# A change to a kernel

A Trainium2 kernel in Tile for eight cores. Each change is traced through the code before it is run; then its result is given, and at the end why.

## The inputs

From the reference program:

~~~python
kernel_name = 'mk_conv_attn_hybrid_d2_conv_nchw512_r2_37b21f'
~~~

The reference program's inputs, by name, type and shape, before any split over the cores:

~~~text
x: bfloat16 [16, 256, 32, 32]
L0_conv_Wq: bfloat16 [32, 256]
L0_conv_bq: bfloat16 [32]
L0_conv_Wk: bfloat16 [32, 256]
L0_conv_bk: bfloat16 [32]
L0_conv_Wv: bfloat16 [32, 256]
L0_conv_bv: bfloat16 [32]
L0_conv_Wo: bfloat16 [256, 32]
L0_conv_bo: bfloat16 [256]
L0_conv_gamma: bfloat16 [1]
L1_attn_K1_w: bfloat16 [256, 256]
L1_attn_K1_b: bfloat16 [256]
L1_attn_Q1_w: bfloat16 [256, 256]
L1_attn_K2_w: bfloat16 [256, 256]
L1_attn_K2_b: bfloat16 [256]
L1_attn_Q2_w: bfloat16 [256, 256]
L1_attn_V_w: bfloat16 [256, 256]
L1_attn_lambda_q1: bfloat16 [8, 1]
L1_attn_lambda_k1: bfloat16 [8, 1]
L1_attn_lambda_q2: bfloat16 [8, 1]
L1_attn_lambda_k2: bfloat16 [8, 1]
L1_attn_gn_w: bfloat16 [256]
L1_attn_gn_b: bfloat16 [256]
L1_attn_out_w: bfloat16 [256, 256]
L1_attn_out_b: bfloat16 [256]
L1_ffn_router: bfloat16 [256, 8]
L1_ffn_shared_gate: bfloat16 [256, 128]
L1_ffn_shared_up: bfloat16 [256, 128]
L1_ffn_shared_down: bfloat16 [128, 256]
L1_ffn_W_gate: bfloat16 [8, 256, 128]
L1_ffn_W_up: bfloat16 [8, 256, 128]
L1_ffn_W_down: bfloat16 [8, 128, 256]
~~~

## The kernel

This version passes the check below.

~~~python
import concourse.bass as bass
from concourse import mybir
from concourse.kernels.custom_comms.operand import get_peer_info
from concourse.libnrt import PhysicalAddress
from concourse.replica_groups import logical_to_physical_core_id
BF = mybir.dt.bfloat16
F32 = mybir.dt.float32
I32 = mybir.dt.int32
AF = mybir.ActivationFunctionType
ALU = mybir.AluOpType
AX = mybir.AxisListType
NB = 2
C = 256
N = 1024
H = 8
E = 8
SCALE = 1.0 / (32.0 ** 0.5)
def input_shard_spec():
    return {"x": (("core_a", "core_b", "hbm"), None, None, None)}
def kernel(tc, ins, outs):
    nc = tc.nc
    out = outs[0]
    V, S, G, T, D = nc.vector, nc.scalar, nc.gpsimd, nc.tensor, nc.sync
    from contextlib import ExitStack
    with ExitStack() as ctx:
        ctx.enter_context(nc.allow_low_precision(reason="bf16 activations"))
        W = ctx.enter_context(tc.tile_pool(name="w", bufs=1))
        A1 = ctx.enter_context(tc.tile_pool(name="act1", bufs=1))
        A2 = ctx.enter_context(tc.tile_pool(name="act2", bufs=2))
        P = ctx.enter_context(tc.tile_pool(name="ps", bufs=1, space=bass.MemoryType.PSUM))
        body(tc, nc, ins, out, W, A1, A2, P, V, S, G, T, D)
def body(tc, nc, ins, out, W, A1, A2, P, V, S, G, T, D):
    cnt = [0]
    def nm(s):
        cnt[0] += 1
        return f"{s}{cnt[0]}"
    def wt(shape, dt=BF, name="w"):
        n = nm(name)
        return W.tile(shape, dt, name=n, tag=n)
    def psS():
        return P.tile([128, 1024], F32, name=nm("pS"), tag="S", bufs=3)
    fbank = {}
    def psF():
        if "f" not in fbank:
            fbank["f"] = P.tile([128, 512], F32, name=nm("pF"), tag="F", bufs=1)
            fbank["i"] = 0
        fbank["i"] ^= 1
        return fbank["f"][:, 256 * fbank["i"]:256 * fbank["i"] + 256]
    def psO():
        return P.tile([128, 512], F32, name=nm("pO"), tag="O", bufs=1)
    def pieces(ps_fn, start=0, width=512):
        n = 256 if ps_fn is psF else 512
        for c in range(0, width, n):
            yield ps_fn()[:, 0:n], slice(start + c, start + c + n)
    xs = ins["x"]
    x_sb = []
    wqkv = wt([96, 256])
    xt0 = wt([128, 2, N], name="x")
    xsrc = [xs[b].rearrange("(k p) h w -> p k (h w)", p=128) for b in range(NB)]
    for k in range(2):
        (D if k == 0 else nc.scalar).dma_start(out=xt0[:, k, :], in_=xsrc[0][:, k, :])
    for i, n in enumerate(("Wq", "Wk", "Wv")):
        (nc.scalar if i % 2 else D).dma_start(out=wqkv[32 * i:32 * i + 32, :], in_=ins["L0_conv_" + n][:, :])
    x_sb.append(xt0)
    def row_bcast(ap, n):
        return ap.rearrange("(o c) -> o c", o=1).to_broadcast([128, n])
    bk4 = wt([128, 1])
    nc.scalar.dma_start(out=bk4[:], in_=ins["L0_conv_bk"].rearrange("(c o z) -> c o z", o=1, z=1).to_broadcast([32, 4, 1]))
    bq_b = wt([128, 32])
    D.dma_start(out=bq_b[:], in_=row_bcast(ins["L0_conv_bq"], 32))
    wv_ext = wt([32, 257])
    D.dma_start(out=wv_ext[:, 0:256], in_=ins["L0_conv_Wv"][:, :])
    D.dma_start(out=wv_ext[:, 256:257], in_=ins["L0_conv_bv"].rearrange("(c o) -> c o", o=1))
    wo_n = wt([128, 2, 32])
    D.dma_start(out=wo_n[:], in_=ins["L0_conv_Wo"].rearrange("(m p) c -> p m c", p=128))
    gam = wt([128, 1])
    nc.scalar.dma_start(out=gam[:], in_=row_bcast(ins["L0_conv_gamma"], 1))
    bo_c = wt([128, 2])
    D.dma_start(out=bo_c[:], in_=ins["L0_conv_bo"].rearrange("(m p) -> p m", p=128))
    def col2(name):
        t = wt([128, 2])
        D.dma_start(out=t[:], in_=ins[name].rearrange("(m p) -> p m", p=128))
        return t
    wn = {}
    def load_w(n):
        t = A2.tile([128, 2, 256], BF, name="wn" + n, tag="a", bufs=6)
        D.dma_start(out=t[:], in_=ins[f"L1_attn_{n}_w"].rearrange("(m p) c -> p m c", p=128))
        wn[n] = t
    load_w("Q1")
    load_w("K1")
    kb = {"K1": col2("L1_attn_K1_b")}
    load_w("V")
    load_w("Q2")
    load_w("K2")
    kb["K2"] = col2("L1_attn_K2_b")
    load_w("out")
    lam_in = wt([128, 4, 8])
    for i, n in enumerate(("q1", "k1", "q2", "k2")):
        D.dma_start(out=lam_in[:, i, :], in_=row_bcast(ins["L1_attn_lambda_" + n].rearrange("a b -> (a b)"), 8))
    xt1 = wt([128, 2, N], name="x")
    D.dma_start(out=xt1[:], in_=xsrc[1])
    x_sb.append(xt1)
    gnw, gnb, outb = col2("L1_attn_gn_w"), col2("L1_attn_gn_b"), col2("L1_attn_out_b")
    rout = wt([128, 2, 8])
    D.dma_start(out=rout[:], in_=ins["L1_ffn_router"].rearrange("(k p) e -> p k e", p=128))
    wg = wt([128, 9, 2, 128], name="wg")
    wu = wt([128, 9, 2, 128], name="wu")
    wd = wt([128, 9, 256], name="wd")
    for t, nsh, nex in ((wg, "gate", "W_gate"), (wu, "up", "W_up")):
        D.dma_start(out=t[:, 0, :, :], in_=ins["L1_ffn_shared_" + nsh].rearrange("(k p) h -> p k h", p=128))
        D.dma_start(out=t[:, 1:9, :, :].rearrange("p e k h -> p (e k) h"), in_=ins["L1_ffn_" + nex].rearrange("e (k p) h -> p (e k) h", p=128))
    D.dma_start(out=wd[:, 0, :], in_=ins["L1_ffn_shared_down"][:, :])
    D.dma_start(out=wd[:, 1:9, :], in_=ins["L1_ffn_W_down"].rearrange("e h c -> h e c"))
    ident = wt([128, 128], name="ident")
    G.memset(ident[:], 0.0)
    G.affine_select(out=ident[:], in_=ident[:], compare_op=ALU.not_equal, fill=1.0, base=0,
                    pattern=[[-1, 128]], channel_multiplier=1)
    cen = wt([128, 2, 256], name="cen")
    V.memset(cen[:], -1.0 / 256)
    for k in range(2):
        V.tensor_scalar(cen[:, k, 128 * k:128 * k + 128], ident[:], -1.0 / 256, None, ALU.add)
    eye2 = wt([128, 2, 256], name="eye2")
    V.memset(eye2[:], 0.0)
    for k in range(2):
        V.tensor_copy(eye2[:, k, 128 * k:128 * k + 128], ident[:])
    cen32 = wt([128, 2, 256], F32, name="cen32")
    V.tensor_copy(cen32[:], cen[:])
    ones_col = wt([128, 1], name="ones_col")
    V.memset(ones_col[:], 1.0 / 256)
    grp = wt([128, 128], F32, name="grp")
    V.memset(grp[:], 0.0)
    for i in range(2):
        V.memset(grp[64 * i:64 * i + 64, 64 * i:64 * i + 64], 1.0 / 64)
    vone = []
    for b in range(NB):
        v = wt([128, 8, H, 33], name="v")
        G.memset(v[:, :, :, 32:33], 1.0)
        vone.append(v)
    pt = P.tile([128, 2048], BF, name="ptw", tag="S", bufs=3)
    wqkvT = wt([128, 2, 96], name="wqkvT")
    for k in range(2):
        T.transpose(pt[:, 128 * k:128 * k + 96], wqkv[:, 128 * k:128 * k + 128], ident[0:96, 0:96])
    V.tensor_copy(wqkvT[:], pt[:, 0:256].rearrange("p (k c) -> p k c", k=2)[:, :, 0:96])
    wkpad = wt([128, 2, 4, 128], name="wkpad")
    V.memset(wkpad[:], 0.0)
    for rr in range(4):
        V.tensor_copy(wkpad[:, :, rr, :].rearrange("p k (c r) -> p k c r", r=4)[:, :, :, rr], wqkvT[:, :, 32:64])
    woT = wt([32, 2, 128], name="woT")
    for m in range(2):
        T.transpose(pt[0:32, 1024 + 128 * m:1024 + 128 * m + 128], wo_n[:, m, :], ident[:])
    V.tensor_copy(woT[:], pt[0:32, 1024:1280].rearrange("p (m c) -> p m c", m=2))
    woTf = woT[:].rearrange("p m c -> p (m c)")
    womean = wt([32, 1], F32)
    V.tensor_reduce(womean[:], woTf, axis=AX.X, op=ALU.add)
    V.tensor_scalar(womean[:], womean[:], 1.0 / 256, None, ALU.mult)
    woTc = wt([32, 256], name="woTc")
    V.tensor_scalar(woTc[:], woTf, womean[:, 0:1], None, ALU.subtract)
    woTl = wt([32, 256], name="woTl")
    V.scalar_tensor_tensor(woTl[:], woTf, womean[:, 0:1], woTc[:], ALU.subtract, ALU.subtract)
    wv32 = wt([32, 257], F32, name="wv32")
    V.tensor_copy(wv32[:], wv_ext[:])
    wT = {}
    outTc = wt([128, 2, 256], name="outTc")
    neglam = wt([128, 8], F32)
    outb32 = wt([128, 2], F32)
    def prep():
        for n in ("Q1", "K1", "V", "Q2", "K2", "out"):
            pt = P.tile([128, 2048], BF, name="ptw" + n, tag="S", bufs=3)
            for m in range(2):
                for k in range(2):
                    T.transpose(pt[:, 256 * k + 128 * m:256 * k + 128 * m + 128], wn[n][:, m, 128 * k:128 * k + 128], ident[:])
            t = wt([128, 2, 256], name="wT" + n)
            S.copy(t[:], pt[:, 0:512].rearrange("p (k c) -> p k c", k=2))
            wT[n] = t
            yield
        wom = wt([128, 2], F32)
        V.tensor_reduce(wom[:], wT["out"][:], axis=AX.X, op=ALU.add)
        V.tensor_scalar(wom[:], wom[:], 1.0 / 256, None, ALU.mult)
        for k in range(2):
            V.tensor_scalar(outTc[:, k, :], wT["out"][:, k, :], wom[:, k:k + 1], None, ALU.subtract)
        l2 = wt([128, 2, 8], F32)
        lv = lam_in[:].rearrange("p (a b) h -> p a b h", b=2)
        V.tensor_tensor(l2[:], lv[:, :, 0, :], lv[:, :, 1, :], ALU.mult)
        S.activation(l2[:], l2[:], AF.Exp)
        V.tensor_tensor(neglam[:], l2[:, 1, :], l2[:, 0, :], ALU.subtract)
        V.tensor_scalar(neglam[:], neglam[:], -0.2, None, ALU.add)
        V.tensor_copy(outb32[:], outb[:])
        V.tensor_copy(outbc[:], center_cols(outb32, psS)[:])
        yield
    def small(shape, dt=F32, name="sm"):
        return A2.tile(shape, dt, name=nm(name), tag=name + "_" + "_".join(map(str, shape)) + str(dt), bufs=4)
    def center_cols(col32, ps_fn):
        ps = ps_fn()
        for m in range(2):
            for k in range(2):
                T.matmul(ps[:, m:m + 1], cen32[:, k, 128 * m:128 * m + 128], col32[:, k:k + 1], start=(k == 0), stop=(k == 1))
        r = small([128, 2], name="cc")
        V.tensor_copy(r[:], ps[:, 0:2])
        return r
    def rsqrt(v_in, n, eps, extra):
        v = small([128, n], name="rs")
        V.tensor_scalar(v[:], v_in, eps, None, ALU.add)
        yi = small([128, n], I32, name="rsi")
        V.tensor_scalar(yi[:], v[:].bitcast(I32), 1, None, ALU.logical_shift_right)
        V.tensor_scalar(yi[:], yi[:], -1.0, float(0x5F3759DF), ALU.mult, ALU.add)
        y = yi[:].bitcast(F32)
        for it in range(2):
            t = small([128, n], name="rst")
            V.tensor_tensor(t[:], y, y, ALU.mult)
            V.scalar_tensor_tensor(t[:], v[:], -0.5, t[:], ALU.mult, ALU.mult)
            y2 = small([128, n], name="rsy")
            V.scalar_tensor_tensor(y2[:], t[:], 1.5, y, ALU.add, ALU.mult)
            y = y2[:]
        return y
    def tmp4(name):
        return A2.tile([128, 2, N], BF, name=nm(name), tag="tmp4", bufs=3)
    def ln_apply(tcen, dst, ps_fn, out):
        fill = ps_fn is psF
        sq = tmp4("sq")
        def square(hf, m):
            sl = slice(512 * hf, 512 * hf + 512)
            if fill:
                G.tensor_tensor(sq[:, m, sl], tcen[:, m, sl], tcen[:, m, sl], ALU.mult)
            else:
                S.activation(sq[:, m, sl], tcen[:, m, sl], AF.Square)
        def inv_std(hs):
            n = 4 * len(hs)
            ps = ps_fn()
            for j in range(n):
                for k in range(2):
                    c = 512 * hs[0] + 128 * j
                    T.matmul(ps[:, j:j + 1], sq[:, k, c:c + 128], ones_col[:], start=(j == 0 and k == 0), stop=(j == n - 1 and k == 1), skip_group_check=True)
            r = rsqrt(ps[:, 0:n], n, 1e-5, None)
            hi = small([128, n], BF, name="rhi")
            V.tensor_copy(hi[:], r)
            lo = small([128, n], BF, name="rlo")
            V.tensor_tensor(lo[:], r, hi[:], ALU.subtract)
            return r, hi, lo
        def scale(hf, hi, lo, j0):
            for pb, sl in pieces(ps_fn, 512 * hf):
                n = (sl.stop - sl.start) // 128
                for j in range(n):
                    o = pb[:, 128 * j:128 * j + 128]
                    jj = sl.start // 128 - j0 + j
                    T.matmul(o, hi[:, jj:jj + 1].to_broadcast([128, 128]), ident[:], start=True, stop=False, skip_group_check=True)
                    T.matmul(o, lo[:, jj:jj + 1].to_broadcast([128, 128]), ident[:], start=False, stop=True, skip_group_check=True)
                for m in range(2):
                    V.tensor_tensor(dst[:, m, sl], tcen[:, m, sl], pb, ALU.mult)
        if fill:
            for hf in range(2):
                for m in range(2):
                    square(hf, m)
            yield 5.4
            r, hi, lo = inv_std((0, 1))
            out["r"] = [r[:, 0:4], r[:, 4:8]]
            yield 3.6
            for hf in range(2):
                scale(hf, hi, lo, 0)
                yield 1.6
        else:
            out["r"] = []
            for hf in range(2):
                for m in range(2):
                    square(hf, m)
                r, hi, lo = inv_std((hf,))
                out["r"].append(r)
                scale(hf, hi, lo, 4 * hf)
                yield
    st = [dict() for _ in range(NB)]
    def stage_l0(b, ps_fn):
        x = x_sb[b]
        pk = ps_fn()
        for rr in range(4):
            for k in range(2):
                T.matmul(pk[:, 0:256], wkpad[:, k, rr, :], x[:, k, 256 * rr:256 * rr + 256], start=(rr == 0 and k == 0), stop=(rr == 3 and k == 1))
        kt = A2.tile([128, 8, 32], F32, name=nm("kt"), tag="kt")
        V.tensor_scalar(kt[:].rearrange("p j d -> p (j d)"), pk[:, 0:256], bk4[:, 0:1], None, ALU.add)
        yield 1.3
        pq = ps_fn()
        for j in range(8):
            for k in range(2):
                lhs = x[:, k, :].rearrange("p (h j) -> p h j", j=8)[:, :, j]
                T.matmul(pq[:, 32 * j:32 * j + 32], lhs, wqkvT[:, k, 0:32], start=(k == 0), stop=(k == 1))
        qt = A2.tile([128, 8, 32], F32, name=nm("qt"), tag="qt")
        V.tensor_tensor(qt[:], pq[:, 0:256].rearrange("p (j d) -> p j d", j=8), bq_b[:].rearrange("p (o d) -> p o d", o=1).to_broadcast([128, 8, 32]), ALU.add)
        yield 1.6
        pl = ps_fn()
        for j in range(8):
            T.matmul(pl[0:32, 0:32], qt[:, j, :], kt[:, j, :], start=(j == 0), stop=(j == 7))
        nm1 = small([32, 1], name="l0m")
        V.tensor_reduce(nm1[:], pl[0:32, 0:32], axis=AX.X, op=ALU.max, negate=True)
        p = small([32, 32], name="l0p")
        sm = small([32, 1], name="l0s")
        S.activation(p[:], pl[0:32, 0:32], AF.Exp, bias=nm1[:, 0:1], accum_out=sm[:])
        V.reciprocal(sm[:], sm[:])
        a = small([32, 32], F32, name="l0a")
        V.tensor_scalar(a[:], p[:], sm[:, 0:1], None, ALU.mult)
        at = small([32, 32], F32, name="l0at")
        V.transpose(at[:], a[:])
        yield 3.5
        m1 = A2.tile([32, 257], BF, name=nm("m1"), tag="m1")
        m1l = A2.tile([32, 256], BF, name=nm("m1l"), tag="m1l")
        pm = ps_fn()
        T.matmul(pm[0:32, 0:256], at[:], wv32[:, 0:256], start=True, stop=True)
        V.tensor_scalar(m1[:, 0:256], pm[0:32, 0:256], gam[0:32, 0:1], None, ALU.mult)
        V.scalar_tensor_tensor(m1l[:], pm[0:32, 0:256], gam[0:32, 0:1], m1[:, 0:256], ALU.mult, ALU.subtract)
        pm = ps_fn()
        T.matmul(pm[0:32, 0:1], at[:], wv32[:, 256:257], start=True, stop=True)
        V.tensor_scalar(m1[:, 256:257], pm[0:32, 0:1], gam[0:32, 0:1], None, ALU.mult)
        yield 2.4
        wc = A2.tile([128, 2, 256], BF, name=nm("weffc"), tag="weffc", bufs=1)
        wcl = A2.tile([128, 2, 256], BF, name=nm("weffl"), tag="weffl", bufs=1)
        wp = A2.tile([128, 2, 256], BF, name=nm("weff"), tag="weff")
        for k in range(2):
            ks = slice(128 * k, 128 * k + 128)
            po_ = ps_fn()[:, 0:256]
            T.matmul(po_, m1[:, ks], woTc[:], start=True, stop=False)
            T.matmul(po_, m1l[:, ks], woTc[:], start=False, stop=False)
            T.matmul(po_, m1[:, ks], woTl[:], start=False, stop=False)
            T.matmul(po_, ident[:], cen[:, k, :], start=False, stop=True)
            V.tensor_copy(wc[:, k, :], po_)
            V.tensor_tensor(wcl[:, k, :], po_, wc[:, k, :], ALU.subtract)
        yield 2.0
        pb = ps_fn()
        for m in range(2):
            T.matmul(pb[:, m:m + 1], woT[:, m, :], m1[:, 256:257], start=True, stop=True)
        beff = A2.tile([128, 2], F32, name=nm("beff"), tag="beff")
        V.tensor_tensor(beff[:], pb[:, 0:2], gbo[:], ALU.add)
        pb = ps_fn()
        for m in range(2):
            T.matmul(pb[:, m:m + 1], woTc[:, 128 * m:128 * m + 128], m1[:, 256:257], start=True, stop=True)
        beffc = small([128, 2], name="beffc")
        V.tensor_tensor(beffc[:], pb[:, 0:2], gboc[:], ALU.add)
        yield 1.6
        tcn = A2.tile([128, 2, N], F32, name=nm("tcen"), tag="tcen")
        for hf in range(2):
            for m in range(2):
                ms = slice(128 * m, 128 * m + 128)
                for pc, sl in pieces(ps_fn, 512 * hf):
                    for wi, w_ in enumerate((wc, wcl)):
                        for k in range(2):
                            T.matmul(pc, w_[:, k, ms], x[:, k, sl], start=(wi == 0 and k == 0), stop=(wi == 1 and k == 1))
                    V.tensor_scalar(tcn[:, m, sl], pc, beffc[:, m:m + 1], None, ALU.add)
                    yield 0.7
        for k in range(2):
            ks = slice(128 * k, 128 * k + 128)
            pe = ps_fn()[:, 0:256]
            T.matmul(pe, m1[:, ks], woTf, start=True, stop=False)
            T.matmul(pe, ident[:], eye2[:, k, :], start=False, stop=True)
            V.tensor_copy(wp[:, k, :], pe)
        st[b].update(weff=wp, beff=beff, tcen=tcn)
        yield 1.4
    def stage_proj(b, ps_fn):
        xn = tmp4("xn")
        yield from ln_apply(st[b]["tcen"], xn, ps_fn, {})
        qk = {}
        for n in ("Q1", "K1", "Q2", "K2"):
            qk[n] = A2.tile([128, 2, N], BF, name=nm(n), tag="p" + n)
        v = vone[b]
        st[b].update(qk=qk)
        i = 0
        ps_fn = yield "ln"
        order = [("Q1", 0, 0), ("K1", 0, 0), ("K1", 0, 1), ("V", 0), ("V", 1), ("V", 2), ("V", 3), ("Q2", 0, 0), ("K2", 0, 0), ("K2", 0, 1),
                 ("Q1", 0, 1), ("Q2", 0, 1), ("Q1", 1, 0), ("K1", 1, 0), ("K1", 1, 1), ("Q2", 1, 0), ("K2", 1, 0), ("K2", 1, 1), ("Q1", 1, 1), ("Q2", 1, 1)]
        for item in order:
            n = item[0]
            if n == "V":
                for jj in range(2):
                    j = 2 * item[1] + jj
                    pp = ps_fn()[:, 0:256]
                    for k in range(2):
                        T.matmul(pp, xn[:, k, 128 * j:128 * j + 128], wT["V"][:, k, :], start=(k == 0), stop=(k == 1))
                    V.tensor_copy(v[:, j, :, 0:32], pp.rearrange("p (h d) -> p h d", h=H))
            else:
                _, m, hf = item
                t = qk[n]
                i += 1
                for pp, sl in pieces(ps_fn, 512 * hf):
                    for k in range(2):
                        T.matmul(pp, wT[n][:, k, 128 * m:128 * m + 128], xn[:, k, sl], start=(k == 0), stop=(k == 1))
                    if ps_fn is not psF and i % 2:
                        if n[0] == "K":
                            S.activation(t[:, m, sl], pp, AF.Identity, bias=kb32[n][:, m:m + 1])
                        else:
                            S.copy(t[:, m, sl], pp)
                    elif n[0] == "K":
                        V.tensor_scalar(t[:, m, sl], pp, kb[n][:, m:m + 1], None, ALU.add)
                    else:
                        V.tensor_copy(t[:, m, sl], pp)
            ready.add((b,) + item)
            ps_fn = (yield 0.9) or ps_fn
    ready = set()
    gbo = wt([128, 2], F32)
    V.tensor_scalar(gbo[:], bo_c[:], gam[:, 0:1], None, ALU.mult)
    gboc = wt([128, 2], F32)
    outbc = wt([128, 2], F32)
    kb32 = {}
    for n in ("K1", "K2"):
        t = wt([128, 2], F32)
        V.tensor_copy(t[:], kb[n][:])
        kb32[n] = t
    def attn(b):
        qk, v = st[b]["qk"], vone[b]
        o = A2.tile([128, 8, C], BF, name=nm("o"), tag="o")
        st[b]["o"] = o
        units = [(hg, qc, s, kp) for hg in range(2) for qc in range(4) for s in range(2) for kp in range(4)]
        live = {}
        def scores(u):
            hg, qc, s, kp = units[u]
            n = str(s + 1)
            yield (b, "Q" + n, hg, qc // 2)
            yield (b, "K" + n, hg, kp // 2)
            qq, kk = (qk["Q1"], qk["K1"]) if s == 0 else (qk["Q2"], qk["K2"])
            ps = [psS(), psS()]
            for k2 in range(2):
                kt = 2 * kp + k2
                for h in range(4):
                    T.matmul(ps[h // 2][:].rearrange("p (h k q) -> p h k q", h=2, k=2)[:, h % 2, k2, :],
                             kk[32 * h:32 * h + 32, hg, 128 * kt:128 * kt + 128],
                             qq[32 * h:32 * h + 32, hg, 256 * qc:256 * qc + 256], start=True, stop=True)
            aa = []
            for hp in range(2):
                a = A2.tile([128, 2, 2, 256], BF, name=nm("a"), tag="a", bufs=6)
                S.activation(a[:].rearrange("p h k q -> p (h k q)"), ps[hp][:], AF.Exp, scale=SCALE)
                aa.append(a)
            live[u] = aa
        def av(u):
            hg, qc, s, kp = units[u]
            yield (b, "V", kp)
            aa = live.pop(u)
            if kp == 0:
                live["o"] = psO()
            po = live["o"]
            pov = po[:, 0:264].rearrange("p (a h d) -> p a h d", a=2, h=4)
            for h in range(4):
                for k2 in range(2):
                    for qt in range(2):
                        first = kp == 0 and h == 0 and k2 == 0 and qt == 0
                        last = kp == 3 and h == 3 and k2 == 1 and qt == 1
                        T.matmul(pov[:, qt, h, :], aa[h // 2][:, h % 2, k2, 128 * qt:128 * qt + 128], v[:, 2 * kp + k2, 4 * hg + h, :],
                                 start=first, stop=last, skip_group_check=True)
            if kp < 3:
                return
            r = small([128, 2, 4], name="den")
            V.reciprocal(r[:], pov[:, :, :, 32])
            if s == 0:
                live["o1"] = A2.tile([128, 2, 4, 32], F32, name=nm("o1"), tag="o1", bufs=2)
                V.tensor_tensor(live["o1"][:], pov[:, :, :, 0:32], r[:].rearrange("p a (h o) -> p a h o", o=1).to_broadcast([128, 2, 4, 32]), ALU.mult)
            else:
                V.tensor_tensor(r[:], r[:], neglam[:, 4 * hg:4 * hg + 4].rearrange("p (o h) -> p o h", o=1).to_broadcast([128, 2, 4]), ALU.mult)
                o2 = A2.tile([128, 2, 4, 32], F32, name=nm("o2"), tag="o2", bufs=2)
                V.tensor_tensor(o2[:], pov[:, :, :, 0:32], r[:].rearrange("p a (h o) -> p a h o", o=1).to_broadcast([128, 2, 4, 32]), ALU.mult)
                G.tensor_tensor(o[:, 2 * qc:2 * qc + 2, 128 * hg:128 * hg + 128],
                                live["o1"][:].rearrange("p a h d -> p a (h d)"), o2[:].rearrange("p a h d -> p a (h d)"), ALU.add)
                ready.add((b, "o", hg, qc))
        yield from scores(0)
        for u in range(len(units)):
            if u + 1 < len(units):
                yield from scores(u + 1)
            yield "mid"
            if u > 0:
                yield from av(u - 1)
            yield "end"
        yield from av(len(units) - 1)
    def stage_gn(b, k, ps_fn):
        o = st[b]["o"]
        if k == 0:
            st[b].update(oT=A2.tile([128, 2, N], BF, name=nm("oT"), tag="oT"), wA=A2.tile([128, 2, 256], BF, name=nm("wA"), tag="wA"),
                         wAc=A2.tile([128, 2, 256], BF, name=nm("wAc"), tag="wAc"), bc=A2.tile([128, 2], BF, name=nm("bc"), tag="bc"))
        oT, wA, wAc, bc = (st[b][n] for n in ("oT", "wA", "wAc", "bc"))
        stt = small([128, 4, 6], name="bst")
        for qc in range(4):
            while (b, "o", k, qc) not in ready:
                yield 1.0
            ptv = ps_fn()[:, 0:256].bitcast(BF)
            for j in range(2):
                T.transpose(ptv[:, 128 * j:128 * j + 128], o[:, 2 * qc + j, 128 * k:128 * k + 128], ident[:])
            V.tensor_copy(oT[:, k, 256 * qc:256 * qc + 256], ptv[:, 0:256])
            V.bn_stats(stt[:, qc, :], oT[:, k, 256 * qc:256 * qc + 256])
            yield 1.0
        mv = small([128, 2], name="bmv")
        V.bn_aggr(mv[:], stt[:])
        ex = small([128, 2], name="bex")
        V.tensor_copy(ex[:, 0:1], mv[:, 0:1])
        V.scalar_tensor_tensor(ex[:, 1:2], mv[:, 0:1], mv[:, 0:1], mv[:, 1:2], ALU.mult, ALU.add)
        yield 1.0
        pg = ps_fn()
        T.matmul(pg[:, 0:2], grp[:], ex[:], start=True, stop=True)
        ge = small([128, 2], name="bge")
        V.tensor_copy(ge[:], pg[:, 0:2])
        var = small([128, 1], name="bvar")
        V.tensor_tensor(var[:], ge[:, 0:1], ge[:, 0:1], ALU.mult)
        V.tensor_tensor(var[:], ge[:, 1:2], var[:], ALU.subtract)
        rs = rsqrt(var[:], 1, 1e-5, None)
        aw = small([128, 1], name="baw")
        V.tensor_tensor(aw[:], rs, gnw[:, k:k + 1], ALU.mult)
        t = small([128, 1], name="bt")
        V.tensor_tensor(t[:], ge[:, 0:1], aw[:], ALU.mult)
        V.tensor_tensor(bc[:, k:k + 1], gnb[:, k:k + 1], t[:], ALU.subtract)
        V.tensor_scalar(wAc[:, k, :], outTc[:, k, :], aw[:, 0:1], None, ALU.mult)
        V.tensor_scalar(wA[:, k, :], wT["out"][:, k, :], aw[:, 0:1], None, ALU.mult)
        yield 4.0
    def stage_post(b, ps_fn):
        oT, wA, wAc, bc = (st[b][n] for n in ("oT", "wA", "wAc", "bc"))
        pb = ps_fn()
        for m in range(2):
            for k in range(2):
                T.matmul(pb[:, m:m + 1], outTc[:, k, 128 * m:128 * m + 128], bc[:, k:k + 1], start=(k == 0), stop=(k == 1))
        biasc = A2.tile([128, 2], F32, name=nm("biasc"), tag="biasc")
        V.tensor_tensor(biasc[:], pb[:, 0:2], outbc[:], ALU.add)
        pb = ps_fn()
        for m in range(2):
            for k in range(2):
                T.matmul(pb[:, m:m + 1], wT["out"][:, k, 128 * m:128 * m + 128], bc[:, k:k + 1], start=(k == 0), stop=(k == 1))
        bias = A2.tile([128, 2], F32, name=nm("bias"), tag="bias")
        V.tensor_tensor(bias[:], pb[:, 0:2], outb32[:], ALU.add)
        yield 1.2
        btot = A2.tile([128, 2], F32, name=nm("btot"), tag="btot")
        V.tensor_tensor(btot[:], bias[:], st[b]["beff"][:], ALU.add)
        tcn = st[b]["tcen"]
        thi, tlo = tmp4("thi"), tmp4("tlo")
        for hf in range(2):
            for m in range(2):
                for py, sl in pieces(ps_fn, 512 * hf):
                    for k in range(2):
                        T.matmul(py, wAc[:, k, 128 * m:128 * m + 128], oT[:, k, sl], start=(k == 0), stop=(k == 1))
                    V.scalar_tensor_tensor(tcn[:, m, sl], py, biasc[:, m:m + 1], tcn[:, m, sl], ALU.add, ALU.add)
                sl = slice(512 * hf, 512 * hf + 512)
                (V.tensor_copy if ps_fn is psF else S.copy)(thi[:, m, sl], tcn[:, m, sl])
                G.tensor_tensor(tlo[:, m, sl], tcn[:, m, sl], thi[:, m, sl], ALU.subtract)
                yield 1.8
        xn2 = A2.tile([128, 2, N], BF, name=nm("xn2"), tag="xn2", bufs=1)
        info = {}
        yield from ln_apply(tcn, xn2, ps_fn, info)
        pr = ps_fn()
        for j in range(8):
            for i_, t_ in enumerate((thi, tlo)):
                for k in range(2):
                    T.matmul(pr[:, 8 * j:8 * j + 8], t_[:, k, 128 * j:128 * j + 128], rout[:, k, :], start=(i_ == 0 and k == 0), stop=(i_ == 1 and k == 1))
        lg = small([128, 8, 8], name="lg")
        for hf in range(2):
            V.tensor_tensor(lg[:, 4 * hf:4 * hf + 4, :], pr[:, 32 * hf:32 * hf + 32].rearrange("p (j e) -> p j e", e=8),
                            info["r"][hf].rearrange("p (j o) -> p j o", o=1).to_broadcast([128, 4, 8]), ALU.mult)
        top = small([128, 8, 8], name="top")
        for j in range(8):
            V.max(top[:, j, :], lg[:, j, :])
        ex = small([128, 8, 8], name="rex")
        V.tensor_tensor(ex[:], lg[:], top[:, :, 0:1].to_broadcast([128, 8, 8]), ALU.subtract)
        S.activation(ex[:], ex[:], AF.Exp)
        den = small([128, 8], name="rden")
        V.tensor_reduce(den[:], ex[:], axis=AX.X, op=ALU.add)
        V.reciprocal(den[:], den[:])
        sel = small([128, 8, 8], name="rsel")
        V.tensor_tensor(sel[:], lg[:], top[:, :, 1:2].to_broadcast([128, 8, 8]), ALU.is_ge)
        V.tensor_tensor(ex[:], ex[:], sel[:], ALU.mult)
        cw = A2.tile([128, 8, 8], BF, name=nm("cw"), tag="cw")
        V.tensor_tensor(cw[:], ex[:], den[:].rearrange("p (j o) -> p j o", o=1).to_broadcast([128, 8, 8]), ALU.mult)
        st[b].update(btot=btot, xn2=xn2, cw=cw)
        yield 3.5
    def ffn_out(b, hf, hh, ps_fn):
        x, oT, wA, wp, btot = (x_sb[b],) + tuple(st[b][k] for k in ("oT", "wA", "weff", "btot"))
        yo = A2.tile([128, 2, 2, 256], BF, name=nm("yo"), tag="yo", bufs=3)
        yout[2 * b + hf] = yo
        for m in range(2):
            ms = slice(128 * m, 128 * m + 128)
            for py, sl in pieces(ps_fn, 512 * hf):
                rl = slice(sl.start - 512 * hf, sl.stop - 512 * hf)
                for k in range(2):
                    T.matmul(py, wp[:, k, ms], x[:, k, sl], start=(k == 0), stop=False)
                for k in range(2):
                    T.matmul(py, wA[:, k, ms], oT[:, k, sl], start=False, stop=False)
                for e in range(9):
                    T.matmul(py, wd[:, e, ms], hh[:, e, rl], start=False, stop=(e == 8))
                    if ps_fn is psF and e % 4 == 0 and e < 8:
                        yield 0.0
                V.tensor_scalar(yo[:, rl.start // 256, m, :], py, btot[:, m:m + 1], None, ALU.add)
                yield 0.8
    def bcast_cw(b, ps_fn):
        cw = st[b]["cw"]
        cwT = A2.tile([8, N], BF, name=nm("cwT"), tag="cwT", bufs=1)
        for hf in range(2):
            for pc, sl in pieces(ps_fn, 512 * hf):
                for c in range(sl.start, sl.stop, 128):
                    T.matmul(pc[0:8, c - sl.start:c - sl.start + 128], cw[:, c // 128, :], ident[:], start=True, stop=True)
                V.tensor_copy(cwT[:, sl], pc[0:8, :])
            D.dma_start(out=cwd[b, hf], in_=cwT[:, 512 * hf:512 * hf + 512])
            yield 1.0
    def load_cb(b, hf, whole=False):
        r = []
        for q in range(2):
            cb = A2.tile([128, 4, 512], BF, name=nm("cb"), tag="tmp4", bufs=3)
            D.dma_start(out=cb[:], in_=cwd[b, hf, 4 * q:4 * q + 4].rearrange("(o e) n -> o e n", o=1).to_broadcast([128, 4, 512]))
            r += [cb] if whole else [cb[:, e, :] for e in range(4)]
        return r
    def stage_ffn_fill(b, ps_fn, ship):
        xn2 = st[b]["xn2"]
        yield from bcast_cw(b, ps_fn)
        for hf in range(2):
            sl = slice(512 * hf, 512 * hf + 512)
            cb = load_cb(b, hf)
            hh = A2.tile([128, 9, 512], BF, name=nm("hh"), tag="hh")
            for e in range(9):
                g = A2.tile([128, 512], BF, name=nm("g"), tag="g", bufs=3)
                for pg, cs in pieces(ps_fn, 512 * hf):
                    for k in range(2):
                        T.matmul(pg, wg[:, e, k, :], xn2[:, k, cs], start=(k == 0), stop=(k == 1))
                    V.tensor_copy(g[:, cs.start - 512 * hf:cs.stop - 512 * hf], pg)
                th = A2.tile([128, 512], F32, name=nm("th"), tag="th", bufs=2)
                S.activation(th[:], g[:], AF.Tanh, scale=0.5)
                yield 0.9
                gu = A2.tile([128, 512], BF, name=nm("gu"), tag="gu", bufs=2)
                for pu, cs in pieces(ps_fn, 512 * hf):
                    for k in range(2):
                        T.matmul(pu, wu[:, e, k, :], xn2[:, k, cs], start=(k == 0), stop=(k == 1))
                    rl = slice(cs.start - 512 * hf, cs.stop - 512 * hf)
                    V.scalar_tensor_tensor(gu[:, rl], g[:, rl], 0.5, pu, ALU.mult, ALU.mult)
                if e == 0:
                    V.scalar_tensor_tensor(hh[:, e, :], th[:], 1.0, gu[:], ALU.add, ALU.mult)
                else:
                    gt = A2.tile([128, 512], BF, name=nm("gt"), tag="gt", bufs=2)
                    V.scalar_tensor_tensor(gt[:], th[:], 1.0, gu[:], ALU.add, ALU.mult)
                    G.tensor_tensor(hh[:, e, :], gt[:], cb[e - 1], ALU.mult)
                yield 1.4
            yield from ffn_out(b, hf, hh, ps_fn)
            for qh in range(2):
                ship(2 * b + hf, qh, yout[2 * b + hf])
            yield 0.0
    def stage_ffn_tail(b, ship):
        xn2 = st[b]["xn2"]
        x, oT, wA, wp, btot = (x_sb[b],) + tuple(st[b][k] for k in ("oT", "wA", "weff", "btot"))
        cbs = {}
        hh = {}
        yo = [A2.tile([128, 2, 2, 256], BF, name=nm("yo"), tag="yo", bufs=3) for _ in range(2)]
        def gates(q, es):
            sl = slice(256 * q, 256 * q + 256)
            hf, rl = q // 2, slice(256 * (q % 2), 256 * (q % 2) + 256)
            if q not in hh:
                hh[q] = A2.tile([128, 9, 256], BF, name=nm("hq"), tag="hh")
            for e in range(es.start, es.stop, 2):
                n = min(2, es.stop - e)
                p = psS()[:].rearrange("p (z e q) -> p z e q", z=2, e=2)
                for z, w_ in enumerate((wg, wu)):
                    for i in range(n):
                        for k in range(2):
                            T.matmul(p[:, z, i, :], w_[:, e + i, k, :], xn2[:, k, sl], start=(k == 0), stop=(k == 1))
                g = A2.tile([128, 2, 256], BF, name=nm("g"), tag="g", bufs=3)
                S.activation(g[:, 0:n, :], p[:, 0, 0:n, :], AF.Silu)
                hv = hh[q][:, e:e + n, :]
                V.tensor_tensor(hv, g[:, 0:n, :], p[:, 1, 0:n, :], ALU.mult)
        def weigh(q):
            hf, rl = q // 2, slice(256 * (q % 2), 256 * (q % 2) + 256)
            for i in range(2):
                hv = hh[q][:, 1 + 4 * i:5 + 4 * i, :]
                V.tensor_tensor(hv, hv, cbs[hf][i][:, :, rl], ALU.mult)
        def outs_(q):
            sl = slice(256 * q, 256 * q + 256)
            hf, rl = q // 2, slice(256 * (q % 2), 256 * (q % 2) + 256)
            py = psO()
            for m in range(2):
                ms = slice(128 * m, 128 * m + 128)
                p = py[:, 256 * m:256 * m + 256]
                for k in range(2):
                    T.matmul(p, wp[:, k, ms], x[:, k, sl], start=(k == 0), stop=False)
                for k in range(2):
                    T.matmul(p, wA[:, k, ms], oT[:, k, sl], start=False, stop=False)
                for e in range(9):
                    T.matmul(p, wd[:, e, ms], hh[q][:, e, :], start=False, stop=(e == 8))
                V.tensor_scalar(yo[hf][:, q % 2, m, :], p, btot[:, m:m + 1], None, ALU.add)
        gates(0, range(0, 6))
        for _ in bcast_cw(b, psF):
            pass
        for hf in range(2):
            cbs[hf] = load_cb(b, hf, True)
        gates(0, range(6, 9))
        for q in range(4):
            if q < 3:
                gates(q + 1, range(0, 4))
            weigh(q)
            outs_(q)
            ship(2 * b + q // 2, q % 2, yo[q // 2])
            if q < 3:
                gates(q + 1, range(4, 9))
    yout = {}
    cwd = nc.dram_tensor("cwd", [NB, 2, 8, 512], BF)
    recv = nc.dram_tensor("recv", [4, 2, 8, 128, 2, 256], BF)
    zt = wt([128, 512])
    G.memset(zt[:], 0.0)
    def zero_recv():
        for blk in range(4):
            for r in range(1, 8):
                G.dma_start(out=recv[blk, :, r].rearrange("q p m c -> p q (m c)"), in_=zt[:].rearrange("p (o c) -> p o c", o=1).to_broadcast([128, 2, 512]))
                yield
    outv = out.rearrange("(r b) (m p) (f h) w -> b f m p r (h w)", b=2, m=2, f=2)
    def send(cc, sem, blk, qh, yo):
        cs = slice(256 * qh, 256 * qh + 256)
        for arm in tc.SwitchCoreId([mybir.EngineType.Pool], n=128):
            base = arm.logical - arm.logical % 8
            r = arm.logical % 8
            if r == 0:
                tot = 0
                for q in range(1, 8):
                    src = PhysicalAddress.from_phys(logical_to_physical_core_id(base + q, arm.node_id_4), node_id=arm.node_id_4)
                    tot += bin(peer_mask(src, arm.pa)).count("1")
                cc.wait_entry_barrier(synchronizes=[])
                cc.wait_inc(sem, tot, acquire=[recv[blk, qh, 1:8]])
            else:
                dst = PhysicalAddress.from_phys(logical_to_physical_core_id(base, arm.node_id_4), node_id=arm.node_id_4)
                cc.remote_dma(recv[blk, qh, r], yo[:, qh], remote_sem=sem,
                              pid=dst.pnc, routing_id=dst.rid, dma_engine_mask=peer_mask(arm.pa, dst))
    def store(blk, qh, yo):
        b, hf = blk // 2, blk % 2
        cs = slice(256 * qh, 256 * qh + 256)
        for m in range(2):
            D.dma_start(out=outv[b, hf, m, :, 0, cs], in_=yo[:, qh, m, :])
            D.dma_start(out=outv[b, hf, m, :, 1:8, cs], in_=recv[blk, qh, 1:8, :, m].rearrange("r p c -> p r c"))
    def chain(*gs):
        for g in gs:
            yield from g()
    def run(*gens):
        gens = list(gens)
        while gens:
            for g in list(gens):
                try:
                    next(g)
                except StopIteration:
                    gens.remove(g)
    class Fill:
        def __init__(self, gen, rate):
            self.gen, self.rate = gen, rate
            self.t, self.at, self.acc = 0.0, 0.0, 0.0
            self.over = False
        def step(self):
            try:
                lat = next(self.gen)
            except StopIteration:
                self.over = True
                return
            self.at = self.t + (lat or 0.0)
        def offer(self):
            self.t += 0.92
            self.acc = min(self.acc + self.rate / 2, 1.5)
            if self.acc >= 1.0 and self.at <= self.t + 0.8 and not self.over:
                self.acc -= 1.0
                self.step()
        def need(self, key):
            while key not in ready:
                assert not self.over, key
                self.step()
    def weave(main, fill, side=iter(())):
        for what in main:
            if isinstance(what, tuple):
                fill.need(what)
            else:
                fill.offer()
                next(side, None)
    def after(what, gen):
        while what not in ready:
            yield 1.0
        yield from gen()
    V.tensor_copy(gboc[:], center_cols(gbo, psS)[:])
    l0 = stage_l0(0, psS)
    run(l0, prep())
    proj0 = stage_proj(0, psS)
    while next(proj0) != "ln":
        pass
    proj0.send(psS)
    for _ in range(3):
        next(proj0)
    def rest0():
        v = proj0.send(psF)
        while True:
            yield v
            try:
                v = next(proj0)
            except StopIteration:
                return
    def fill_proj(b):
        g = stage_proj(b, psF)
        v = next(g)
        while True:
            if v == "ln":
                v = g.send(psF)
            yield v
            try:
                v = next(g)
            except StopIteration:
                return
    def mark(b, g):
        n = 0
        for v in g:
            n += v == "end"
            if n == 35:
                ready.add((b, "hg0"))
            yield v
        ready.add((b, "end"))
    cms = []
    def open_cc():
        cm = tc.collective(replica_groups=[list(range(8))], shared_outs=[recv[:]], sems=8)
        cms.append(cm)
        cms.append(cm.__enter__())
        yield 0.0
    def ship(blk, qh, yo):
        cc = cms[1]
        send(cc, cc.sems[2 * blk + qh], blk, qh, yo)
        store(blk, qh, yo)
    ET = mybir.EngineType
    with tc.manual_schedule(engines={ET.PE, ET.Activation, ET.DVE, ET.Pool}):
        fill = Fill(chain(rest0, lambda: stage_l0(1, psF), lambda: fill_proj(1), lambda: after((0, "end"), open_cc),
                          lambda: stage_gn(0, 0, psF), lambda: stage_gn(0, 1, psF), lambda: stage_post(0, psF),
                          lambda: stage_ffn_fill(0, psF, ship),
                          lambda: stage_gn(1, 0, psF), lambda: stage_gn(1, 1, psF)), 1.7)
        weave(mark(0, attn(0)), fill, zero_recv())
        weave(mark(1, attn(1)), fill)
        while not fill.over:
            fill.step()
    run(stage_post(1, psS))
    stage_ffn_tail(1, ship)
    cms[0].__exit__(None, None, None)
def peer_mask(src, dst):
    return get_peer_info(src, dst).peer_dma_mask
~~~

## The check

Each version is built for the chip and then run in the instruction-level simulator with its race detector on. The run must end, and the outputs must be finite and agree with the reference within bounds. A version can fail by a data race, a semaphore race, a deadlock, NaN or inf, wrong values, a read of memory that it has not written, or a refusal by the build. The simulator fills memory that was never written with NaN and refuses most reads of bytes that still belong to an earlier tile. Tile gives a tile its slot at its first write; tiles of one tag take their slots in the order in which the code first writes them, while other ready work may be reordered; a deadlock over slots is found when the kernel is built.

## Change 1, to the kernel above

~~~diff
--- before.py
+++ after.py
@@ -39,17 +39,15 @@
         return W.tile(shape, dt, name=n, tag=n)
     def psS():
         return P.tile([128, 1024], F32, name=nm("pS"), tag="S", bufs=3)
-    fbank = {}
+    fl = {"i": 0, "o": None, "hold": None}
     def psF():
-        if "f" not in fbank:
-            fbank["f"] = P.tile([128, 512], F32, name=nm("pF"), tag="F", bufs=1)
-            fbank["i"] = 0
-        fbank["i"] ^= 1
-        return fbank["f"][:, 256 * fbank["i"]:256 * fbank["i"] + 256]
+        fl["i"] = fl["i"] ^ 1 if fl["o"] is None else fl["o"] ^ 1
+        return P.tile([128, 512], F32, name=nm("pF"), tag=f"F{fl['i']}", bufs=1)[:]
     def psO():
-        return P.tile([128, 512], F32, name=nm("pO"), tag="O", bufs=1)
+        fl["o"] = (fl["i"] if fl["hold"] is None else fl["hold"]) ^ 1
+        return P.tile([128, 512], F32, name=nm("pO"), tag=f"F{fl['o']}", bufs=1)
     def pieces(ps_fn, start=0, width=512):
-        n = 256 if ps_fn is psF else 512
+        n = 512
         for c in range(0, width, n):
             yield ps_fn()[:, 0:n], slice(start + c, start + c + n)
     xs = ins["x"]
@@ -83,7 +81,7 @@
         return t
     wn = {}
     def load_w(n):
-        t = A2.tile([128, 2, 256], BF, name="wn" + n, tag="a", bufs=6)
+        t = A2.tile([128, 2, 256], BF, name="wn" + n, tag="a", bufs=10)
         D.dma_start(out=t[:], in_=ins[f"L1_attn_{n}_w"].rearrange("(m p) c -> p m c", p=128))
         wn[n] = t
     load_w("Q1")
@@ -256,7 +254,7 @@
             yield 3.6
             for hf in range(2):
                 scale(hf, hi, lo, 0)
-                yield 1.6
+                yield 0.4
         else:
             out["r"] = []
             for hf in range(2):
@@ -337,11 +335,15 @@
             for m in range(2):
                 ms = slice(128 * m, 128 * m + 128)
                 for pc, sl in pieces(ps_fn, 512 * hf):
+                    fl["hold"] = fl["i"]
                     for wi, w_ in enumerate((wc, wcl)):
                         for k in range(2):
                             T.matmul(pc, w_[:, k, ms], x[:, k, sl], start=(wi == 0 and k == 0), stop=(wi == 1 and k == 1))
+                        if wi == 0 and ps_fn is psF:
+                            yield 0.0
+                    fl["hold"] = None
                     V.tensor_scalar(tcn[:, m, sl], pc, beffc[:, m:m + 1], None, ALU.add)
-                    yield 0.7
+                    yield 0.0
         for k in range(2):
             ks = slice(128 * k, 128 * k + 128)
             pe = ps_fn()[:, 0:256]
@@ -388,7 +390,7 @@
                     else:
                         V.tensor_copy(t[:, m, sl], pp)
             ready.add((b,) + item)
-            ps_fn = (yield 0.9) or ps_fn
+            ps_fn = (yield 0.0) or ps_fn
     ready = set()
     gbo = wt([128, 2], F32)
     V.tensor_scalar(gbo[:], bo_c[:], gam[:, 0:1], None, ALU.mult)
@@ -420,7 +422,7 @@
                              qq[32 * h:32 * h + 32, hg, 256 * qc:256 * qc + 256], start=True, stop=True)
             aa = []
             for hp in range(2):
-                a = A2.tile([128, 2, 2, 256], BF, name=nm("a"), tag="a", bufs=6)
+                a = A2.tile([128, 2, 2, 256], BF, name=nm("a"), tag="a", bufs=10)
                 S.activation(a[:].rearrange("p h k q -> p (h k q)"), ps[hp][:], AF.Exp, scale=SCALE)
                 aa.append(a)
             live[u] = aa
@@ -453,15 +455,24 @@
                 G.tensor_tensor(o[:, 2 * qc:2 * qc + 2, 128 * hg:128 * hg + 128],
                                 live["o1"][:].rearrange("p a h d -> p a (h d)"), o2[:].rearrange("p a h d -> p a (h d)"), ALU.add)
                 ready.add((b, "o", hg, qc))
+            fl["o"], fl["i"] = None, fl["o"]
         yield from scores(0)
-        for u in range(len(units)):
-            if u + 1 < len(units):
+        n = len(units)
+        for u in range(n):
+            if u + 1 < n:
                 yield from scores(u + 1)
-            yield "mid"
-            if u > 0:
-                yield from av(u - 1)
-            yield "end"
-        yield from av(len(units) - 1)
+            if u % 4 == 3:
+                todo = [u - 3, u - 2]
+            elif u % 4 == 0 and u:
+                todo = [u - 2, u - 1]
+            else:
+                todo = []
+            yield 0.28 if todo else 0.6
+            for w in todo:
+                yield from av(w)
+            yield 0.28 if todo else 0.6
+        yield from av(n - 2)
+        yield from av(n - 1)
     def stage_gn(b, k, ps_fn):
         o = st[b]["o"]
         if k == 0:
@@ -528,7 +539,7 @@
                 sl = slice(512 * hf, 512 * hf + 512)
                 (V.tensor_copy if ps_fn is psF else S.copy)(thi[:, m, sl], tcn[:, m, sl])
                 G.tensor_tensor(tlo[:, m, sl], tcn[:, m, sl], thi[:, m, sl], ALU.subtract)
-                yield 1.8
+                yield 0.3
         xn2 = A2.tile([128, 2, N], BF, name=nm("xn2"), tag="xn2", bufs=1)
         info = {}
         yield from ln_apply(tcn, xn2, ps_fn, info)
@@ -564,17 +575,20 @@
         for m in range(2):
             ms = slice(128 * m, 128 * m + 128)
             for py, sl in pieces(ps_fn, 512 * hf):
-                rl = slice(sl.start - 512 * hf, sl.stop - 512 * hf)
+                fl["hold"] = fl["i"]
                 for k in range(2):
                     T.matmul(py, wp[:, k, ms], x[:, k, sl], start=(k == 0), stop=False)
                 for k in range(2):
                     T.matmul(py, wA[:, k, ms], oT[:, k, sl], start=False, stop=False)
                 for e in range(9):
-                    T.matmul(py, wd[:, e, ms], hh[:, e, rl], start=False, stop=(e == 8))
+                    T.matmul(py, wd[:, e, ms], hh[:, :, e, :], start=False, stop=(e == 8))
                     if ps_fn is psF and e % 4 == 0 and e < 8:
                         yield 0.0
-                V.tensor_scalar(yo[:, rl.start // 256, m, :], py, btot[:, m:m + 1], None, ALU.add)
-                yield 0.8
+                fl["hold"] = None
+                V.tensor_scalar(yo[:, :, m, :], py.rearrange("p (q c) -> p q c", q=2), btot[:, m:m + 1], None, ALU.add)
+                yield 0.0
+    def halves(ap):
+        return ap.rearrange("p (q c) -> p q c", q=2)
     def bcast_cw(b, ps_fn):
         cw = st[b]["cw"]
         cwT = A2.tile([8, N], BF, name=nm("cwT"), tag="cwT", bufs=1)
@@ -598,7 +612,7 @@
         for hf in range(2):
             sl = slice(512 * hf, 512 * hf + 512)
             cb = load_cb(b, hf)
-            hh = A2.tile([128, 9, 512], BF, name=nm("hh"), tag="hh")
+            hh = A2.tile([128, 2, 9, 256], BF, name=nm("hh"), tag="hh", bufs=1)
             for e in range(9):
                 g = A2.tile([128, 512], BF, name=nm("g"), tag="g", bufs=3)
                 for pg, cs in pieces(ps_fn, 512 * hf):
@@ -607,7 +621,7 @@
                     V.tensor_copy(g[:, cs.start - 512 * hf:cs.stop - 512 * hf], pg)
                 th = A2.tile([128, 512], F32, name=nm("th"), tag="th", bufs=2)
                 S.activation(th[:], g[:], AF.Tanh, scale=0.5)
-                yield 0.9
+                yield 0.0
                 gu = A2.tile([128, 512], BF, name=nm("gu"), tag="gu", bufs=2)
                 for pu, cs in pieces(ps_fn, 512 * hf):
                     for k in range(2):
@@ -615,12 +629,12 @@
                     rl = slice(cs.start - 512 * hf, cs.stop - 512 * hf)
                     V.scalar_tensor_tensor(gu[:, rl], g[:, rl], 0.5, pu, ALU.mult, ALU.mult)
                 if e == 0:
-                    V.scalar_tensor_tensor(hh[:, e, :], th[:], 1.0, gu[:], ALU.add, ALU.mult)
+                    V.scalar_tensor_tensor(hh[:, :, e, :], halves(th[:]), 1.0, halves(gu[:]), ALU.add, ALU.mult)
                 else:
                     gt = A2.tile([128, 512], BF, name=nm("gt"), tag="gt", bufs=2)
                     V.scalar_tensor_tensor(gt[:], th[:], 1.0, gu[:], ALU.add, ALU.mult)
-                    G.tensor_tensor(hh[:, e, :], gt[:], cb[e - 1], ALU.mult)
-                yield 1.4
+                    G.tensor_tensor(hh[:, :, e, :], halves(gt[:]), halves(cb[e - 1]), ALU.mult)
+                yield 0.0
             yield from ffn_out(b, hf, hh, ps_fn)
             for qh in range(2):
                 ship(2 * b + hf, qh, yout[2 * b + hf])
@@ -629,13 +643,13 @@
         xn2 = st[b]["xn2"]
         x, oT, wA, wp, btot = (x_sb[b],) + tuple(st[b][k] for k in ("oT", "wA", "weff", "btot"))
         cbs = {}
+        hall = A2.tile([128, 2, 9, 256], BF, name=nm("hh"), tag="hh", bufs=1)
         hh = {}
         yo = [A2.tile([128, 2, 2, 256], BF, name=nm("yo"), tag="yo", bufs=3) for _ in range(2)]
         def gates(q, es):
             sl = slice(256 * q, 256 * q + 256)
             hf, rl = q // 2, slice(256 * (q % 2), 256 * (q % 2) + 256)
-            if q not in hh:
-                hh[q] = A2.tile([128, 9, 256], BF, name=nm("hq"), tag="hh")
+            hh[q] = hall[:, q % 2]
             for e in range(es.start, es.stop, 2):
                 n = min(2, es.stop - e)
                 p = psS()[:].rearrange("p (z e q) -> p z e q", z=2, e=2)
@@ -655,7 +669,7 @@
         def outs_(q):
             sl = slice(256 * q, 256 * q + 256)
             hf, rl = q // 2, slice(256 * (q % 2), 256 * (q % 2) + 256)
-            py = psO()
+            py = psF()
             for m in range(2):
                 ms = slice(128 * m, 128 * m + 128)
                 p = py[:, 256 * m:256 * m + 256]
@@ -725,8 +739,8 @@
                 except StopIteration:
                     gens.remove(g)
     class Fill:
-        def __init__(self, gen, rate):
-            self.gen, self.rate = gen, rate
+        def __init__(self, gen):
+            self.gen = gen
             self.t, self.at, self.acc = 0.0, 0.0, 0.0
             self.over = False
         def step(self):
@@ -736,11 +750,11 @@
                 self.over = True
                 return
             self.at = self.t + (lat or 0.0)
-        def offer(self):
+        def offer(self, pe):
             self.t += 0.92
-            self.acc = min(self.acc + self.rate / 2, 1.5)
-            if self.acc >= 1.0 and self.at <= self.t + 0.8 and not self.over:
-                self.acc -= 1.0
+            self.acc = min(self.acc + pe, 1.1)
+            if self.acc >= 0.55 and self.at <= self.t + 0.1 and not self.over:
+                self.acc -= 0.55
                 self.step()
         def need(self, key):
             while key not in ready:
@@ -751,7 +765,7 @@
             if isinstance(what, tuple):
                 fill.need(what)
             else:
-                fill.offer()
+                fill.offer(what)
                 next(side, None)
     def after(what, gen):
         while what not in ready:
@@ -786,12 +800,7 @@
             except StopIteration:
                 return
     def mark(b, g):
-        n = 0
-        for v in g:
-            n += v == "end"
-            if n == 35:
-                ready.add((b, "hg0"))
-            yield v
+        yield from g
         ready.add((b, "end"))
     cms = []
     def open_cc():
@@ -808,7 +817,7 @@
         fill = Fill(chain(rest0, lambda: stage_l0(1, psF), lambda: fill_proj(1), lambda: after((0, "end"), open_cc),
                           lambda: stage_gn(0, 0, psF), lambda: stage_gn(0, 1, psF), lambda: stage_post(0, psF),
                           lambda: stage_ffn_fill(0, psF, ship),
-                          lambda: stage_gn(1, 0, psF), lambda: stage_gn(1, 1, psF)), 1.7)
+                          lambda: stage_gn(1, 0, psF), lambda: stage_gn(1, 1, psF)))
         weave(mark(0, attn(0)), fill, zero_recv())
         weave(mark(1, attn(1)), fill)
         while not fill.over:
~~~

### Trace

1. The hunks in order:
- `psF`/`psO`: tags `F` and `O` (one bank each) become `F0` and `F1`, steered by `fl`. `pieces` always gives 512 columns.
- Tag `a`: `bufs` 6 to 10, at the `wn` tiles and at the exp tiles.
- Several fill yields get smaller numbers.
- `stage_l0`: a yield inside the two-weight accumulation, with `fl["hold"]` around it.
- `av`/`attn`: `fl["o"]` is reset after kp 3; the `av` calls are batched by two; the yields are floats.
- `ffn_out` and both ffn stages: `hh` becomes `[128, 2, 9, 256]` with `bufs=1`; the tail slices `hall`; `outs_` takes `psF`.
- `Fill` loses `rate`, `offer` takes `pe`, and `mark` loses "hg0".

2. PSUM space. Tag `S` has 3 slots of 1024 fp32, which is 2 banks each, so 6 banks. `F0` and `F1` are 512 fp32 each, one bank apiece. The total is 8, which the Trainium skill's PSUM page gives as all there are. It fits exactly.

3. SBUF space. An `a` tile is 2·2·256·2 = 2048 B, so four more slots add 8192 B. `hh` was two slots of 9·512·2 = 9216 B and is now one, so 9216 B go. The net change is -1024 B, and the passing version had room.

4. Can a new `F` tile wait for a tile of its tag whose readers come later in program order? PE, ACT, DVE and Pool follow emitted order, so that would be a deadlock if matmuls of the old tile are emitted behind the new tile's first one. The tiles that stay open across a yield are the attention accumulator and the two places with `hold`.
- While an accumulator is open, `psF` takes `fl["o"] ^ 1`, never its bank.
- With a fill tile in bank X and `hold = X`, `psO` takes X^1.
- If an accumulator in X^1 closes while X is held, `fl["o"], fl["i"] = None, fl["o"]` evaluates the right side first, giving i = X^1. The next `psO` still reads `hold` and takes X^1 again.
- After the hold ends with no accumulator, `psF` gives X, whose `tensor_scalar` reader is already emitted.
The two open tiles never share a bank.

5. Do other fill tiles straddle a yield without `hold`? `pk`, `pq`, `pl`, `pm`, `po_`, `pb` and `pe` in `stage_l0` are evacuated before the yield. In `stage_gn`, `ptv` and `pg` are too. `inv_std` runs `rsqrt` at once; `scale` multiplies before its yield; `py` in `stage_post` is read before `yield 0.3`; `pr` is read before 3.5. In the ffn fill, `pg` goes to `g` and `pu` to `gu` before the yields. `hold` is set from `fl["i"]` directly after `pieces` made the tile, with only one fill generator running. In the `psS` run of `stage_l0` no accumulator is taken meanwhile. None is left open.

6. Accumulation bits. An open fill group spans attention matmuls, but those go to `S` banks or the other `F` bank. By the Trainium skill's PSUM page a first matmul clears bits only in its own bank, so the partial sums survive. In `outs_` the m = 1 group starts in the bank of m = 0 after that group's last matmul; data is kept, and nothing more accumulates on m = 0.

7. Is each unit's `av` run once, in order? u = 3: `av(0)`, `av(1)`. u = 4: `av(2)`, `av(3)`. Middle, u = 35: 32, 33; u = 36: 34, 35. Last, u = 63: 60, 61, then `av(62)`, `av(63)` after the loop. The kp = 0 call allocates and kp = 3 closes; kp below 3 returns before the reset line. All 64 are covered.

8. Slots of `a`. At u = 3, `scores(4)` is emitted before `av(0)`: units 0 to 4 are live, 10 tiles. At u = 4, units 2 to 5, 8 tiles. At u = 7, units 4 to 8, 10 again. Ten slots are just enough, so no exp waits on a later `av`. The `wn` tiles were read by `prep` earlier. The count closes.

9. `hh` with one slot. The hf = 1 tile's first DVE write waits for the last `ffn_out` matmul of hf = 0, emitted earlier, since `yield from ffn_out` completes first. `hall` is first written in the tail after the fill is over. In the tail, `gates(q+1)` writes half (q+1) % 2 while `outs_(q)` reads q % 2; the half it overwrites was read by `outs_(q-1)`, emitted earlier and tracked by Tile. For q = 0 to 3 the halves are 0, 1, 0, 1. `gates` for one q runs in two calls and reassigns the same view. Each e 0 to 8 is written before `weigh` and `outs_`: `range(0,6)` plus `range(6,9)`, or `range(0,4)` plus `range(4,9)`.

10. Shapes. `halves(th[:])`, `halves(gu[:])` and `halves(cb[e - 1])` are `[128, 2, 256]`, matching `hh[:, :, e, :]`. `yo[:, :, m, :]` matches the rearranged `py`. The matmul takes `hh[:, :, e, :]` (2×256) against flat `py` of 512. The element counts and order agree, and 512 is within one bank; whether the builder demands equal ranks for a matmul is not shown by these lines, though an operand is steps and counts. This stays a small residue. `ptv` is still a 256-column fp32 view, 512 bf16. The GpSimd product reads only SBUF.

11. Does the fill advance enough? `attn(1)` reads `st[1]["qk"]` at its start, set before the "ln" yield. Offers in `attn(0)`: 128. The sums are 33 units × 1.2 + 31 × 0.56 = 57, or about 100 steps at 0.55 less latency stalls. Needed: about 17 for `rest0`, 15 for `stage_l0(1)` and 4 for the norm; their latencies add to under 30 units, near 30 offers. About 66 of 128 suffices. `zero_recv` still gets 128 calls for 28 DMAs, before `open_cc`.

12. Names. "hg0" has no reader, `rl` is gone from `ffn_out` with its uses, and `offer` and `Fill` match their callers. `weave` still separates tuples from floats. The collective's waits and `ship` calls are unchanged in order.

13. Weighing: nothing certain appears. The riskiest new access is the shared `F0`/`F1` pair with tiles open across yields, closed by `fl["o"] = (fl["i"] if fl["hold"] is None else fl["hold"]) ^ 1` together with `fl["o"] ^ 1` in `psF`. The 3-D matmul operand leaves a small doubt. A pass is expected.

Verdict before the run: it passes the check (chance of passing: 86 in 100).

### Result

The version passed the check.

## Why change 1 passed

A near version deadlocked:

~~~text
concourse.bass_interp.DeadlockException: Deadlock detected!
Tile pO817_4450 (needed by I-4451, InstMatmult from kernel.py::438) is waiting for a slot of tag 'F1' of pool 'ps' (bufs=1); all of that tag's slots are held by pF812_4426.
If the tiles on a line above must be live at the same time, raise bufs= for their tag or give some of them another tag.
Core 0, ins I-4452, InstMatmult from kernel.py::438 deadlocked waiting for instruction I-4451, InstMatmult from kernel.py::438 to start in instruction I-4452
Core 0, ins I-4453, InstMatmult from kernel.py::438 deadlocked waiting for instruction I-4451, InstMatmult from kernel.py::438 to start in instruction I-4453
[cut]
~~~

From that version to this one (the hunks that bear on the fault; one other is left out):

~~~diff
--- before.py
+++ after.py
@@ -40,10 +40,11 @@
     def psS():
         return P.tile([128, 1024], F32, name=nm("pS"), tag="S", bufs=3)
-    fl = {"i": 0, "o": False}
+    fl = {"i": 0, "o": None, "hold": None}
     def psF():
-        fl["i"] = 0 if fl["o"] else fl["i"] ^ 1
+        fl["i"] = fl["i"] ^ 1 if fl["o"] is None else fl["o"] ^ 1
         return P.tile([128, 512], F32, name=nm("pF"), tag=f"F{fl['i']}", bufs=1)[:]
     def psO():
-        return P.tile([128, 512], F32, name=nm("pO"), tag="F1", bufs=1)
+        fl["o"] = (fl["i"] if fl["hold"] is None else fl["hold"]) ^ 1
+        return P.tile([128, 512], F32, name=nm("pO"), tag=f"F{fl['o']}", bufs=1)
     def pieces(ps_fn, start=0, width=512):
         n = 512
@@ -428,5 +433,4 @@
             if kp == 0:
                 live["o"] = psO()
-                fl["o"] = True
             po = live["o"]
             pov = po[:, 0:264].rearrange("p (a h d) -> p a h d", a=2, h=4)
@@ -452,5 +456,5 @@
                                 live["o1"][:].rearrange("p a h d -> p a (h d)"), o2[:].rearrange("p a h d -> p a (h d)"), ALU.add)
                 ready.add((b, "o", hg, qc))
-            fl["o"], fl["i"] = False, 1
+            fl["o"], fl["i"] = None, fl["o"]
         yield from scores(0)
         n = len(units)
@@ -572,4 +576,5 @@
             ms = slice(128 * m, 128 * m + 128)
             for py, sl in pieces(ps_fn, 512 * hf):
+                fl["hold"] = fl["i"]
                 for k in range(2):
                     T.matmul(py, wp[:, k, ms], x[:, k, sl], start=(k == 0), stop=False)
@@ -580,4 +585,5 @@
                     if ps_fn is psF and e % 4 == 0 and e < 8:
                         yield 0.0
+                fl["hold"] = None
                 V.tensor_scalar(yo[:, :, m, :], py.rearrange("p (q c) -> p q c", q=2), btot[:, m:m + 1], None, ALU.add)
                 yield 0.0
~~~

The riskiest point is a fill tile left open across a yield, because attention can open its accumulator there while only `F0` and `F1` exist, one slot each.

In the near version `psO` always took `F1`. With no accumulator open, `psF` flipped `fl["i"]` and could also put a fill tile in `F1`. `ffn_out` yields between its `wd` matmuls (`yield 0.0`), so its `py` could still be unread when `av` called `psO`. The message shows this: `pO817`, needed by I-4451, waits for `F1`, held by `pF812`. That `pF812` is a `py` of `ffn_out` is likely, since the message does not name its users. Its remaining matmuls would be emitted after I-4451 on the same engine, so the slot could not come free.

The rule comes from the code and the message: engine order is fixed by `manual_schedule`, so a new tile must not need a slot whose release waits for instructions emitted later on the same engine.

Now `fl["hold"] = fl["i"]` records the open bank, and `psO` takes `(fl["i"] if fl["hold"] is None else fl["hold"]) ^ 1`. Conversely `psF` takes `fl["o"] ^ 1` while an accumulator is open. If an accumulator closes during a hold, `fl["i"]` changes to its bank but `fl["hold"]` does not, so the next `psO` still avoids `py`.

The trace in hindsight. The forecast was right. Step 4 decided it: it followed the held fill bank and the accumulator bank through opening, closing and reopening, and step 5 checked that the other fill tiles it names are read before their yields. Step 11 is off in one count: "about 17 for `rest0`" should be 16, since `order` has 20 items and four are done before `rest0` starts. The needed steps are still 36, because one more step is required after the four norm yields to set `qk`'s stage past "ln". The other counts hold: 8 banks, 10 live `a` tiles, and 33 × 1.2 + 31 × 0.56 = 56.96. The run settles the doubt in step 10: the matmul with `hh[:, :, e, :]` against flat `py` builds and gives right values in the simulator. A chip run was not run.

To carry over. When a kernel with a fixed engine order lets two interleaved streams share single-slot PSUM tags, list every tile that stays open across a yield and check that the other stream's next tile avoids that exact slot, also after an accumulator closes in between.
